# A change to a kernel

A Trainium2 kernel in raw Bass. Each change is traced through the code before it is run; then its result is given, and at the end why.

## The inputs

From the reference program:

~~~python
kernel_name = 'mk_metaformer_d2_conv_nchw128_r2_4f5443'
~~~

The reference program's inputs, by name, type and shape:

~~~text
x: float32 [16, 64, 36, 100]
L0_conv_w_d: float32 [64, 64, 1, 9]
L0_conv_w_u: float32 [64, 64, 1, 9]
L0_conv_w_r: float32 [64, 64, 9, 1]
L0_conv_w_l: float32 [64, 64, 9, 1]
L0_ffn_gate_w: float32 [32, 64]
L0_ffn_gate_b: float32 [32]
L0_ffn_weight1: float32 [32, 65, 256]
L0_ffn_weight2: float32 [32, 257, 64]
L1_conv_w_d: float32 [64, 64, 1, 9]
L1_conv_w_u: float32 [64, 64, 1, 9]
L1_conv_w_r: float32 [64, 64, 9, 1]
L1_conv_w_l: float32 [64, 64, 9, 1]
L1_ffn_W: float32 [64, 64]
L1_ffn_V: float32 [64, 64]
L1_ffn_gamma: float32 [64]
L1_ffn_beta: float32 [64]
~~~

## The kernel

This version passes the check below. Parts that the changes do not touch are left out, as marked.

~~~python
import concourse.bass as bass
from concourse import mybir
from contextlib import ExitStack
B, C, H, W = 16, 64, 36, 100
HB = B // 2
S = H * W
HP, WP = H // 2, W // 2
SLOT = S // 2
HALF = (HB + 1) * SLOT
KT = 9
OFFS = (0, -2, -1, 1, 2)
NO = len(OFFS)
CH_ROWS = 4
CH = CH_ROWS * W
NCH = H // CH_ROWS
RING = 3
E, D1, HID, D2, TOPK = 32, C + 1, 256, 257, 8
NG = 4
TC = 120
NTC = S // TC
EDGE = 2
SPLIT_TAPS = 2 * 2 * NO * 128
SPLIT_LINES = 4 * HB * (WP + 2 * EDGE)
SEG = 30
BODY = 4
EPS_C, EPS_T, EPS_BN = 1e-6, 1e-5, 1e-5
GONE = -3e38
def metaformer(nc, x, conv_w, gate_w, gate_b, weight1, weight2, rnn_w, rnn_v, gamma, beta, out, t_dram, x1_dram, x2_dram):
    fp32 = mybir.dt.float32
    ALU = mybir.AluOpType
    ACT = mybir.ActivationFunctionType
    ds = bass.ds
    with ExitStack() as ctx:
        def sb(name, shape):
            return ctx.enter_context(nc.sbuf_tensor(name, shape, fp32))
        def sem(name):
            return ctx.enter_context(nc.semaphore(name))
        img = sb("img", [128, 2 * HALF])
        with nc.sbuf_tensor("split", [128, SPLIT_TAPS + SPLIT_LINES], mybir.dt.float32r) as split:
            pass
        xl = sb("xl", [128, 2 * S])
        ring = sb("ring", [128, RING * CH])
        sums = sb("sums", [128, RING * CH])
        sq = sb("sq", [128, 2 * CH])
        rstd = sb("rstd", [128, CH])
        pick = sb("pick", [128, 254])
        spread = sb("spread", [128, 5 * 128])
        taps = sb("taps", [128, 4 * NO * 128])
        tt = sums[0:TC, 0:2 * 384]
        pooled = sb("pooled", [D1, B * E])
        ident = sb("ident", [128, 128])
        centre = sb("centre", [128, 128])
        average = sq[:, 0:128]
        gate = sb("gate", [128, 2 * 128])
        gbias = sb("gbias", [128, 1])
# ... lines 56 to 59 left out
        vt = sb("vt", [65, 64])
        wraw_r = sb("wraw_r", [64, 128])
        wbd = sb("wbd", [128, 128])
        gb = sb("gb", [64, 2])
        bns = sb("bns", [128, NG * 2 * NCH * 6])
        bnm = sb("bnm", [128, 16])
        fold = sb("fold", [128, 128])
        warm = sb("warm", [1, 1])
        eps = sb("eps", [128, 5])
        ones = sb("ones", [1, B])
        PS = [ctx.enter_context(nc.psum_tensor(f"ps{i}", [128, 512], fp32)) for i in range(8)]
        def half(buf, h):
            return buf[h * 64:(h + 1) * 64]
# ... lines 73 to 82 left out
        def split_line(h, part):
            n = HB * (WP + 2 * EDGE)
            a = SPLIT_TAPS + (2 * h + part) * n
            return split[:, a:a + n].rearrange("p (b j) -> p b j", b=HB)
        def line_pairs(h, part, d=0):
            return split_line(h, part)[:, :, EDGE + d:EDGE + d + WP]
        slots = img[:, :].rearrange("p (z b t) -> p z b t", z=2, b=HB + 1)
        lh = slots[:, 0, 1, 0:2 * NG * 128]
        def w1_at(e):
            z, b = [(0, 1), (0, 3), (0, 5), (0, 7), (0, 8)][e // 7]
            return slots[0:D1, z, b, (e % 7) * HID:(e % 7 + 1) * HID]
        def w2_at(c, e):
            return slots[:, 1, 1 + 2 * (2 * c + e // 16), (e % 16) * C:(e % 16 + 1) * C]
        def b2_at(e, n=1):
            if e < 16:
                return slots[0:1, 1, 8, e * C:(e + n) * C]
            return xl[0:1, S + 2560 + (e - 16) * C:S + 2560 + (e - 16 + n) * C]
# ... lines 100 to 118 left out
        ln = [Norm(f"ln{i}") for i in range(4)]
# ... lines 120 to 139 left out
        SPREAD = (PS[4], PS[7])
        STEPS = [H - 1, H - 2, W - 1, W - 2]
        LINES0 = [1, H, 2 * H - 1, 2 * H + W - 2]
        STEPS0 = [0, H - 1, 2 * H - 3, 2 * H + W - 4]
        LINES = 2 * H + 2 * W - 4
        assert LINES == LINES0[3] + STEPS[3]
        def nat(t):
            v = t if len(t.shape) == 3 else t.rearrange("b c h w -> b c (h w)")
            return v.rearrange("(h b) c t -> h c b t", h=2)
        def nat_all(t):
            return t.rearrange("b c t -> c b t")
        def rows_view(p, h):
            return img[p[0]:p[1], h * HALF:(h + 1) * HALF].rearrange("p (b r j) -> p b r j", r=H, j=WP)
        def cols_view(p, h):
            return img[p[0]:p[1], h * HALF:(h + 1) * HALF].rearrange("p (b r j) -> p b r j", r=W, j=HP)
        LOW, HIGH, ALL = (0, 64), (64, 128), (0, 128)
        SIDE = (LOW, HIGH)
        def shape_of(k):
            rows = k < 2
            view, n, pairs = (rows_view, H, WP) if rows else (cols_view, W, HP)
            if k % 2 == 0:
                return view, int(rows), (lambda s: s), (lambda s: s + 1), pairs
            return view, int(rows), (lambda s: s * -1 + (n - 1)), (lambda s: s * -1 + (n - 2)), pairs
        def each_step(eng, k, step):
            n, first = STEPS[k], sum(STEPS[:k])
            with eng.Fori(0, n // 2) as j:
                for u in range(2):
                    step(j * 2 + u, [PS[2 * ((first + u) % 2) + h] for h in range(2)])
            if n % 2:
                step(n - 1, [PS[2 * (first % 2) + h] for h in range(2)])
        SRC = [nat(x), nat(x), nat(t_dram), nat(x1_dram)]
        DST = [None, nat(t_dram), nat(x1_dram), nat(x2_dram)]
        EPS = [EPS_C, EPS_T, EPS_C, EPS_T]
        N2 = 2 * NCH
        def index(u, k):
            g, d, v = u
            return g * N2 + (d * N2 + v * NCH + k)
        def ring_use(u, k):
            g, d, v = u
            return g * (N2 // RING) + (d * N2 + v * NCH + k) // RING
        def units_before(u):
            g, d, v = u
            return g * 2 + (2 * d + v)
        def batch(i, u):
            g, d, v = u
            return g * 2 + (2 * d + v) if i != 2 else g * -2 + (HB - 1 - 2 * d - v)
        def pipeline(eng, i, phase, ending=None):
            if i == 1:
                with eng.Fori(0, NG) as g:
                    phase(None, (g, 0, 0))
                    phase((g, 0, 0), (g, 0, 1))
                    phase((g, 0, 1), None)
                    ending(g)
            else:
                phase(None, (0, 0, 0))
                with eng.Fori(0, NG - 1) as g:
                    phase((g, 0, 0), (g, 0, 1))
                    phase((g, 0, 1), (g, 1, 0))
                phase((NG - 1, 0, 0), (NG - 1, 0, 1))
                phase((NG - 1, 0, 1), None)
        def stat_rows(n):
            return n % 4, 2 * (n // 4)
        def token_pieces(k):
            a, b = k * CH, (k + 1) * CH
            if b <= SLOT:
                return [(0, 0, a, CH)]
            if a >= SLOT:
                return [(0, 1, a - SLOT, CH)]
            return [(0, 0, a, SLOT - a), (SLOT - a, 1, 0, b - SLOT)]
        def slot_tokens(z, b, a, m):
            return slots[:, z, ds(b, 1), a:a + m].rearrange("p b t -> p (b t)")
        def whole(b):
            return slots[:, :, ds(b, 1), :].rearrange("p z b t -> p z (b t)")
        spare = slots[:, :, HB, :]
        def own(eng):
            eng.sem_inc(passed, 1)
        NIT = S // (BODY * SEG)
        HIT = NIT // 2
        block = ctx.enter_context(nc.Block())
        def sp_norm(sp, i, meanwhile=None):
            st = ln[i]
            def turn(g, final=False):
# ... lines 222 to 224 left out
                def chunk(t, n):
                    v, k = n // NCH, n % NCH
                    return t[:, :, ds(at[v], 1), k * CH:(k + 1) * CH].rearrange("h c b t -> h c (b t)")
                for n in range(N2):
                    r = n % RING
                    if DST[i] is None:
                        sp.wait_ge(st.centred, g * N2 + (n + 1))
                        own(sp)
                    else:
                        sp.wait_ge(st.summed, g * N2 + (n + 1))
                        sp.dma_start(chunk(DST[i], n), sums[:, r * CH:(r + 1) * CH]).then_inc(st.stored[r], 16)
                    if not final or n + RING < N2:
                        sp.dma_start(ring[:, r * CH:(r + 1) * CH], chunk(SRC[i], n + RING)).then_inc(st.loaded[r], 16)
            for r in range(RING):
                sp.dma_start(ring[:, r * CH:(r + 1) * CH],
                             SRC[i][:, :, batch(i, (0, 0, 0)), r * CH:(r + 1) * CH]).then_inc(st.loaded[r], 16)
            with sp.Fori(0, NG - 1) as g:
                turn(g)
# ... lines 243 to 245 left out
            if DST[i] is not None:
                for r in range(RING):
                    sp.wait_ge(st.stored[r], 16 * NG * (N2 // RING))
        def load_w1(sp, part):
            z, b = [(0, 1), (0, 3), (0, 5), (0, 7), (0, 8)][part]
            e0 = 7 * part
            n = min(7, E - e0)
            sp.dma_start(slots[0:D1, z, b, 0:n * HID].rearrange("p (e h) -> p e h", e=n),
                         weight1[e0:e0 + n].rearrange("e d h -> d e h")).then_inc(ew_dma, 16)
        def load_w2(sp, part):
            c, e0 = part // 2, 16 * (part % 2)
            sp.dma_start(slots[:, 1, 1 + 2 * part, 0:16 * C].rearrange("p (e o) -> p e o", e=16),
                         weight2[e0:e0 + 16, c * 128:(c + 1) * 128, :].rearrange("e p o -> p e o")).then_inc(ew_dma, 16)
        def early_weights(sp):
            sp.wait_ge(ln[1].copied, NG * N2)
            for part in range(1, 4):
                load_w1(sp, part)
                load_w2(sp, part)
            sp.wait_ge(prob_ready, 2 * NG)
            load_w1(sp, 0)
            load_w2(sp, 0)
        def sp_taps(sp, l):
            for q in range(4):
                sp.dma_start(half(wraw, q % 2)[:, (q // 2) * C * KT:(q // 2 + 1) * C * KT],
                             conv_w[4 * l + q].rearrange("o i a b -> o (i a b)")).then_inc(wdma[l], 16)
        @block.sync
        def _(sp):
            sp.dma_start(graw[:, :], gate_w).then_inc(setup_dma, 16)
            for q in range(4):
                sp.dma_start(gbias[q * E:(q + 1) * E, :], gate_b.rearrange("(e a) -> e a", a=1)).then_inc(setup_dma, 16)
            sp_taps(sp, 0)
            sp.dma_start(wraw_r[:, 0:64], rnn_w).then_inc(rdma, 16)
            sp.dma_start(wraw_r[:, 64:128], rnn_v).then_inc(rdma, 16)
            sp.dma_start(gb[:, 0:1], gamma.rearrange("(e a) -> e a", a=1)).then_inc(rdma, 16)
            sp.dma_start(gb[:, 1:2], beta.rearrange("(e a) -> e a", a=1)).then_inc(rdma, 16)
            sp_norm(sp, 0)
            sp_norm(sp, 1, meanwhile=lambda: early_weights(sp))
            sp.wait_ge(pool_read, NG)
            sp.wait_ge(prob_saved, NG)
            load_w1(sp, 4)
            for e0 in (0, 16):
                sp.dma_start(b2_at(e0, 16).rearrange("p (e o) -> p e o", e=16),
                             weight2[e0:e0 + 16, HID:D2, :].rearrange("e p o -> p e o")).then_inc(ew_dma, 16)
            sp_taps(sp, 1)
            sp_norm(sp, 2)
            sp_norm(sp, 3)
            sp.wait_ge(rnn_ready, 1)
            with sp.Fori(0, NIT) as i:
                sp.dma_start(x2b, nat_all(x2_dram)[:, :, ds(i * (BODY * SEG), BODY * SEG)]).then_inc(x2_in, 16)
                sp.wait_ge(added, i * BODY + 2 * BODY)
                sp.dma_start(nat_all(out.rearrange("b c h w -> b c (h w)"))[:, :, ds(i * (BODY * SEG), BODY * SEG)],
                             ob).then_inc(out_st, 16)
            sp.wait_ge(out_st, 16 * (NIT + 1))
        @block.gpsimd
        def _(pool):
            done = [0]
            def alone(ins):
                done[0] += 1
                ins.then_inc(pool_done, 1)
                pool.wait_ge(pool_done, done[0])
            for buf, value in ((ident, 0.0), (average, 0.0), (fold, 0.0), (gate, 0.0), (wbd, 0.0), (taps, 0.0), (ones, 1.0),
                               (pooled, 1.0)):
                alone(pool.memset(buf[:, :], value))
            for n, value in enumerate(EPS + [EPS_BN]):
                alone(pool.memset(eps[:, n:n + 1], value))
            for h in range(2):
                alone(pool.memset(half(average, h)[:, h * 64:(h + 1) * 64], 1.0 / C))
            for base in (0, 64, -64):
                alone(pool.affine_select(out=fold[:, :], in_=fold[:, :], compare_op=ALU.not_equal, fill=0.5, base=base,
                                         pattern=[[-1, 128]], channel_multiplier=1))
            pool.affine_select(out=ident[:, :], in_=ident[:, :], compare_op=ALU.not_equal, fill=1.0, base=0,
                               pattern=[[-1, 128]], channel_multiplier=1).then_inc(consts, 1)
            alone(pool.memset(pick[:, :], 0.0))
            for h in range(2):
                alone(pool.memset(half(pick, h)[:, 126 + h:127 + h], 1.0 / C))
            alone(pool.memset(spread[:, :], 0.0))
            pool.sem_inc(pick_ready, 1)
            for n in range(N2 + 2):
                for h in range(2):
                    q, p = stat_rows(n)
                    part = spread[:, p * 64 + h * 64:p * 64 + (h + 1) * 64]
                    alone(pool.affine_select(out=part, in_=part, compare_op=ALU.not_equal, fill=1.0, base=-(32 * q + p + h),
                                             pattern=[[0, 64]], channel_multiplier=1))
            pool.sem_inc(spread_ready, 1)
            with pool.Fori(0, NG) as g:
                pool.wait_ge(prob_ready, g * 2 + 2)
                own(pool)
                pool.tensor_copy(whole(2 * g), spare).then_inc(prob_saved, 1)
            pool.wait_ge(eo_mm, 1)
            pool.memset(lh, 0.0).then_inc(lh_zero, 1)
            pool.wait_ge(lh_ready, 1)
            pool.tensor_copy(lhg[:, :], lh[:, (NG - 1) * 256:NG * 256]).then_inc(lhg_ready, 1)
            with pool.Fori(0, NG - 1) as g:
                pool.wait_ge(ln[2].summed, g * N2 + N2)
                own(pool)
                pool.tensor_copy(lhg[:, :], lh[:, ds(g * -256 + (NG - 2) * 256, 256)]).then_inc(lhg_ready, 1)
        def pe_taps(pe, l):
            pe.wait_ge(wdma[l], 64)
            wk = wraw.rearrange("p (a i k) -> p a k i", a=2, k=KT)
            for a in range(2):
                for k in range(KT):
                    if a == 1 and k % 4 == 0:
                        pe.wait_ge(wcp[l], k // 4 + 1)
                    last = pe.transpose(PS[4 + k // 4][0:64, (k % 4) * 128:(k % 4 + 1) * 128], wk[:, a, k, :], ident[:, :])
                    if k % 4 == 3 or k == KT - 1:
                        last.then_inc(wtr[l], 1)
        def pe_norm(pe, i, before=None, after=None, ending=None):
            st = ln[i]
            source = sums if DST[i] is not None else ring
            def phase(b, a):
                for n in range(NCH + 2):
                    if a and n < NCH:
                        r = n % RING
                        if before:
                            for m in ((0, 1) if n == 0 else (n + 1,)):
                                if m < NCH:
                                    before(a, m)
                        if i == 0:
                            pe.wait_ge(st.loaded[r], (ring_use(a, n) + 1) * 16)
                        else:
                            pe.wait_ge(st.summed, index(a, n + 1))
                        if n >= RING:
                            pe.wait_ge(st.kept, index(a, n - RING + 1))
                        pe.matmul(PS[r][:, 0:CH], centre[:, :], source[:, r * CH:(r + 1) * CH], start=True, stop=True
                                  ).then_inc(st.centred, 1)
                    if b and n < NCH:
                        if n == 0:
                            pe.wait_ge(st.rstd, units_before(b) + 1)
                        q, p = stat_rows(n)
                        if n >= 2:
                            pe.wait_ge(st.normed, index(b, n - 1))
                        pe.matmul(SPREAD[n % 2][:, 0:CH], spread[32 * q:32 * q + 32, p * 64:p * 64 + 128],
                                  rstd[32 * q:32 * q + 32, :], start=True, stop=True).then_inc(st.spread, 1)
                    if a and n >= 2:
                        m = n - 2
                        q, p = stat_rows(m)
                        c0 = 126 - 32 * q - p
                        j = (a[2] * NCH + m) % 2
                        pe.wait_ge(st.squared, index(a, m + 1))
                        if m == 0 and b:
                            pe.wait_ge(st.std, units_before(b) + 1)
                        pe.matmul(PS[3][:, 0:CH], pick[:, c0:c0 + 128], sq[:, j * CH:(j + 1) * CH],
                                  start=(m == 0), stop=(m == NCH - 1)).then_inc(st.var, 1)
                    if b and n >= 2 and after:
                        after(b, n - 2)
            pipeline(pe, i, phase, ending)
        def pe_rows(pe, l, k):
            def step(s, banks):
                for h in range(2):
                    acc = banks[h][:, 0:HB * WP].rearrange("p (b j) -> p b j", b=HB)
                    def products(tap_part, line_part):
                        for d in OFFS:
                            t0 = (k * NO + d + 2) * 128
                            ins = pe.matmul(acc, taps_part[tap_part][:, t0:t0 + 128], line_pairs(h, line_part, d),
                                            start=(tap_part == line_part == 0 and d == OFFS[0]),
                                            stop=(line_part == 1 and d == OFFS[-1]))
                        return ins
                    pe.wait_ge(hi[l][h], s + LINES0[k])
                    products(0, 0)
                    products(1, 0)
                    pe.wait_ge(lo[l][h], s + LINES0[k])
                    products(0, 1).then_inc(conv[l][h], 1)
            each_step(pe, k, step)
        def pe_columns(pe, l, k):
            view, s0, src, _, pairs = shape_of(k)
            with pe.Fori(0, STEPS[k]) as s:
                at = pe.snap(src(s))
                for h in range(2):
                    acc = PS[h][:, 0:HB * pairs].rearrange("p (b j) -> p b j", b=HB)
                    v = view(ALL, h)
                    pe.wait_ge(state[l][h], s + LINES0[k])
                    for n, d in enumerate(OFFS):
                        lo, hi = max(0, -d), min(pairs, pairs - d)
                        last = pe.matmul(acc[:, :, lo:hi], taps[:, (k * NO + d + 2) * 128:(k * NO + d + 3) * 128],
                                         v[:, s0:s0 + HB, ds(at, 1), lo + d:hi + d].rearrange("p b r j -> p b (r j)"),
                                         start=(n == 0), stop=(n == NO - 1))
                    last.then_inc(conv[l][h], 1)
        def pe_layer(pe, l):
            pe.wait_ge(taps_lo[l], 1)
            pe_rows(pe, l, 0)
            pe_rows(pe, l, 1)
            pe_columns(pe, l, 2)
            pe_columns(pe, l, 3)
        def logits(pe, u, k):
            g, _, v = u
            if v == 0:
                return
            if k >= 2:
                pe.wait_ge(ln[1].taken, g * NCH + (k - 1))
            pe.wait_ge(ln[1].normed, index(u, k + 1))
            for v in range(2):
                last = pe.matmul(PS[5 + k % 2][:, 0:CH], gate[:, v * 128:(v + 1) * 128],
                                 xl[:, v * S + k * CH:v * S + (k + 1) * CH], start=(v == 0), stop=(v == 1))
            last.then_inc(ln[1].mixed, 1)
        def pooling(pe, g):
            for c in range(NTC + 1):
                if c in (0, NTC // 2):
                    pe.wait_ge(prob_ready, g * 2 + (c // (NTC // 2) + 1))
                    own(pe)
                if c < NTC:
                    bank = PS[5 + c % 2]
                    if c >= 2:
                        pe.wait_ge(tt_ready[c % 2], g * (NTC // 2) + c // 2)
                    pe.transpose(bank[0:TC, 0:128], slots[:, c // (NTC // 2), HB, (c % (NTC // 2)) * TC:(c % (NTC // 2) + 1) * TC], ident[:, :])
                    for v in range(2):
                        last = pe.transpose(bank[0:TC, 128 + v * 128:256 + v * 128],
                                            xl[:, v * S + c * TC:v * S + (c + 1) * TC], ident[:, :])
                    last.then_inc(transposed, 1)
                if c >= 1:
                    m = c - 1
                    pe.wait_ge(tt_ready[m % 2], g * (NTC // 2) + (m // 2 + 1))
                    o = (m % 2) * 384
                    for v in range(2):
                        last = pe.matmul(PS[v][:, 0:64], tt[:, o + 128 + v * 128:o + 256 + v * 128],
                                         tt[:, o + v * 64:o + (v + 1) * 64], start=(m == 0), stop=(m == NTC - 1))
                    last.then_inc(pool_mm, 1)
            pe.wait_ge(pool_read, g + 1)
        def mixture(pe, u, k):
            g, d, v = u
            n = v * NCH + k
            if n == 0:
                pe.wait_ge(lhg_ready, g + (d + 1))
            if n >= 2:
                pe.wait_ge(ln[2].summed, index(u, k - 1))
            for o, z, a, m in token_pieces(k):
                last = pe.matmul(PS[5 + n % 2][:, o:o + m], lhg[:, (1 - v) * 128:(2 - v) * 128],
                                 slot_tokens(z, g * -2 + (HB - 2 - 2 * d), a, m), start=True, stop=True)
            last.then_inc(ln[2].mixed, 1)
        def rnn_input(pe, u, k):
            g, _, v = u
            n = v * NCH + k
            if k >= 2:
                pe.wait_ge(ln[3].taken, index(u, k - 1))
            pe.wait_ge(ln[3].normed, index(u, k + 1))
            for o, z, a, m in token_pieces(k):
                last = pe.matmul(PS[5 + k % 2][:, o:o + m], wbd[:, :], slot_tokens(z, g * 2 + v, a, m), start=True, stop=True)
            last.then_inc(ln[3].mixed, 1)
        def fill_input(pe, bank, h, z, t0, s, c0, w, first):
            acc = PS[bank][0:64, 0:SEG * B].rearrange("p (t b) -> p b t", b=B)
            images = img[:, :].rearrange("p (z n) -> p z n", z=2)[:, ds(z, 1), s * SEG:s * SEG + HB * SLOT]
            tok = images.rearrange("p z (b t) -> p (z b) t", b=HB)[:, :, ds(t0 + c0, w)]
            pe.matmul(acc[:, h * HB:(h + 1) * HB, c0:c0 + w], wsc[h], tok, start=first, stop=True, skip_group_check=True)
        @block.tensor
        def _(pe):
# ... lines 490 to 501 left out
            pe.wait_ge(spread_ready, 1)
            pe_norm(pe, 0)
            pe_layer(pe, 0)
            pe.wait_ge(gate_ready, 1)
            pe_norm(pe, 1, after=lambda u, k: logits(pe, u, k), ending=lambda g: pooling(pe, g))
            pe.wait_ge(ew_dma, 16 * 11)
            pv = pooled[:, :].rearrange("p (b e) -> p e b", e=E)
            for e in range(E):
                for c in range(2):
# ... lines 511 to 529 left out
            pe_norm(pe, 2, before=lambda u, k: mixture(pe, u, k))
            pe_layer(pe, 1)
            pe.wait_ge(rnn_w_ready, 1)
            pe_norm(pe, 3, after=lambda u, k: rnn_input(pe, u, k))
            pe.wait_ge(bn_dve, 1)
            pe.matmul(PS[7][:, 0:1], fold[:, :], bnm[:, 0:1], start=True, stop=True).then_inc(bn_pe, 1)
            pe.wait_ge(bn_dve, 2)
            pe.matmul(PS[7][:, 2:3], fold[:, :], bnm[:, 3:4], start=True, stop=True).then_inc(bn_pe, 1)
            pe.wait_ge(bn_dve, 3)
            pe.transpose(PS[7][0:64, 64:128], wrow, ident[0:64, 0:64])
# ... lines 540 to 565 left out
        def split_taps(act, l):
            act.wait_ge(taps_ready[l], 1)
            act.wait_ge(ln[2 * l].normed, NG * N2)
            act.activation(taps_part[0], taps[:, 0:2 * NO * 128], ACT.Copy).then_inc(taps_hi[l], 1)
        def act_relayout(act, l):
            relayout(act, l, 1, lambda o, a: act.activation(o, a, ACT.Copy))
# ... lines 572 to 586 left out
        def act_norm(act, i, copy=False, ending=None):
            st = ln[i]
            def natural(u, k):
                r = k % RING
                if k >= RING or i == 3 and (u[1] or u[2] or not isinstance(u[0], int)) or i == 1 and u[2]:
                    act.wait_ge(st.stored[r], ring_use(u, k) * 16)
                    own(act)
                for h in range(2):
                    for hp in range(2):
                        dst = half(sums, h)[:, r * CH:(r + 1) * CH].rearrange("p (r w) -> p r w", w=W)[:, hp::2, :]
                        src = cols_view(SIDE[hp], h)[:, ds(batch(i, u), 1), :, k * (CH_ROWS // 2):(k + 1) * (CH_ROWS // 2)]
                        last = act.activation(dst, src.rearrange("p b w j -> p j (b w)"), ACT.Copy)
                last.then_inc(st.copied, 1)
            def phase(b, a):
                if not a:
                    return
                for n in range(NCH + 1):
                    if copy and n < NCH:
                        natural(a, n)
                    if n >= 1:
                        m = n - 1
                        j = (a[2] * NCH + m) % 2
                        act.wait_ge(st.kept, index(a, m + 1))
                        if m >= 2:
                            act.wait_ge(st.var, index(a, m - 1))
                        act.activation(sq[:, j * CH:(j + 1) * CH], xl[:, a[2] * S + m * CH:a[2] * S + (m + 1) * CH], ACT.Square
                                       ).then_inc(st.squared, 1)
                if b:
                    act.wait_ge(st.spread, index(b, NCH))
                act.wait_ge(st.var, index(a, NCH))
                act.activation(rstd[:, :], PS[3][:, 0:CH], ACT.Sqrt, bias=eps[:, i:i + 1]).then_inc(st.std, 1)
            pipeline(act, i, phase, ending)
        def take_logits(act, g, k):
            act.wait_ge(ln[1].mixed, g * NCH + (k + 1))
            for o, z, a, m in token_pieces(k):
                last = act.activation(spare[:, z, a:a + m], PS[5 + k % 2][:, o:o + m], ACT.Identity, bias=gbias[:, 0:1])
            last.then_inc(ln[1].taken, 1)
        def route(act, g):
            for k in range(NCH):
# ... lines 626 to 628 left out
            own(act)
            act.activation(whole(2 * g), spare, ACT.Exp, bias=stat[:, 0:1], accum_out=stat[:, 1:2]).then_inc(exp_done, 1)
            sums_stored(act, g)
            for c in range(1, NTC, 2):
# ... lines 633 to 641 left out
        def sums_stored(eng, g):
            for r in range(RING):
                eng.wait_ge(ln[1].stored[r], g * (16 * N2 // RING) + 16 * N2 // RING)
            own(eng)
        def take_transposed(eng, g, c, move):
            eng.wait_ge(transposed, g * NTC + (c + 1))
            if c >= 2:
                eng.wait_ge(pool_mm, g * NTC + (c - 1))
            move(tt[:, (c % 2) * 384:(c % 2 + 1) * 384], PS[5 + c % 2][0:TC, 0:384]).then_inc(tt_ready[c % 2], 1)
        @block.scalar
        def _(act):
            act.wait_ge(setup_dma, 80)
            act.wait_ge(consts, 1)
            act_norm(act, 0)
            split_taps(act, 0)
            act_relayout(act, 0)
            for h in range(2):
                act.wait_ge(state[0][h], LINES)
            act_norm(act, 1, copy=True, ending=lambda g: route(act, g))
            for j in range(2):
                act.wait_ge(hid_mm, j + 1)
                act.activation(hidden[:, j * 512:(j + 1) * 512], PS[j][:, :], ACT.Gelu).then_inc(hid_act, 1)
            act_norm(act, 2)
            split_taps(act, 1)
            act_relayout(act, 1)
            for h in range(2):
                act.wait_ge(state[1][h], LINES)
            for r in range(RING):
                act.wait_ge(ln[2].stored[r], 16 * NG * (N2 // RING))
            act_norm(act, 3, copy=True)
            act.wait_ge(bn_pe, 2)
            act.activation(bnm[0:64, 4:5], PS[7][0:64, 2:3], ACT.Sqrt, bias=eps[0:64, 4:5]).then_inc(bn_std, 1)
            act.wait_ge(rnn_ready, 1)
            act.activation(warm[:, :], ones[0:1, 0:1], ACT.Sigmoid)
            with act.Fori(0, NIT) as i:
                for s in range(BODY):
                    act.wait_ge(added, i * BODY + (s + 1))
                    for t in range(SEG):
                        n = s * SEG + t
                        act.wait_ge(step_mm, n + 1)
                        if n == BODY * SEG - 1:
                            act.sem_clear(step_mm)
                        act.activation(yb[0:64, s, :, t], PS[s % 2][0:64, t * B:(t + 1) * B], ACT.Sigmoid).then_inc(step_y, 1)
# ... lines 685 to 701 left out
        def dve_norm(dve, i, later=None, ending=None):
            st = ln[i]
            def total(u, k):
                r = k % RING
                dve.wait_ge(st.loaded[r], (ring_use(u, k) + 1) * 16)
                if i == 2:
                    if k >= RING or u[1] or u[2]:
                        dve.wait_ge(st.stored[r], ring_use(u, k) * 16)
                    dve.wait_ge(st.mixed, index(u, k + 1))
                    add = PS[5 + (u[2] * NCH + k) % 2][:, 0:CH]
                else:
                    dve.wait_ge(st.copied, index(u, k + 1))
                    add = sums[:, r * CH:(r + 1) * CH]
                dve.tensor_tensor(sums[:, r * CH:(r + 1) * CH], add, ring[:, r * CH:(r + 1) * CH], ALU.add).then_inc(st.summed, 1)
            def keep(u, k):
                c0 = u[2] * S + k * CH
                dve.wait_ge(st.centred, index(u, k + 1))
                dve.tensor_copy(xl[:, c0:c0 + CH], PS[k % RING][:, 0:CH]).then_inc(st.kept, 1)
            def scale(u, k, at):
                c0 = u[2] * S + k * CH
                xc, rs = xl[:, c0:c0 + CH], SPREAD[k % 2][:, 0:CH]
                dve.wait_ge(st.spread, index(u, k + 1))
                if i in (0, 2):
                    for h in range(2):
                        for wp in range(2):
                            dst = rows_view(SIDE[wp], h)[:, ds(at, 1), k * CH_ROWS:(k + 1) * CH_ROWS, :]
                            parity = (lambda t: half(t, h).rearrange("p (r j e) -> p r j e", j=WP, e=2)[:, :, :, wp])
                            last = dve.tensor_tensor(dst.rearrange("p b r j -> p (b r) j"), parity(xc), parity(rs), ALU.mult)
                elif i == 1:
                    last = dve.tensor_tensor(xc, xc, rs, ALU.mult)
                else:
                    for o, z, a, c in token_pieces(k):
                        last = dve.tensor_tensor(slot_tokens(z, batch(i, u), a, c), xc[:, o:o + c], rs[:, o:o + c], ALU.mult)
                last.then_inc(st.normed, 1)
            def phase(b, a):
                if b and i in (0, 2):
                    at = batch(i, b) + 1
                    if not isinstance(b[0], int):
                        at = dve.snap(at)
                else:
                    at = None
                for n in range(NCH + 3):
                    if a and n < NCH and i > 0:
                        total(a, n)
                    if a and 1 <= n <= NCH:
                        keep(a, n - 1)
                    if b and 1 <= n <= NCH:
                        scale(b, n - 1, at)
                    if b and n >= 3 and later:
                        later(b, n - 3)
                if a:
                    dve.wait_ge(st.std, units_before(a) + 1)
                    dve.reciprocal(rstd[:, :], rstd[:, :]).then_inc(st.rstd, 1)
            pipeline(dve, i, phase, ending)
        def dve_route(dve, g):
            dve.wait_ge(ln[1].taken, g * NCH + NCH)
            own(dve)
            dve.max(top8[:, :], spare).then_inc(top_max, 1)
            dve.wait_ge(top_max, g + 1)
            dve.tensor_scalar(stat[:, 0:1], top8[:, 0:1], -1.0, None, ALU.mult).then_inc(top_found, 1)
            other = slots[:, :, 1, :]
            dve.match_replace(other, top8[:, :], spare, GONE).then_inc(replaced, 1)
            dve.wait_ge(exp_done, g + 1)
            own(dve)
            dve.reciprocal(stat[:, 2:3], stat[:, 1:2]).then_inc(inverse, 1)
            dve.wait_ge(replaced, g + 1)
            own(dve)
            def keep_top(z):
                dve.scalar_tensor_tensor(out=spare[:, z], in0=other[:, z], scalar=GONE / 2, in1=whole(2 * g)[:, z],
                                         op0=ALU.is_lt, op1=ALU.mult).then_inc(kept_top, 1)
            def scale(z):
                dve.wait_ge(kept_top, g * 2 + (z + 1))
                if z == 0:
                    dve.wait_ge(inverse, g + 1)
                own(dve)
                dve.tensor_scalar(spare[:, z], spare[:, z], stat[:, 2:3], None, ALU.mult).then_inc(prob_ready, 1)
            keep_top(0)
            scale(0)
            sums_stored(dve, g)
            for c in range(0, NTC, 2):
                take_transposed(dve, g, c, lambda o, a: dve.tensor_copy(o, a))
                if c == 0:
                    keep_top(1)
                if c == 2:
                    scale(1)
        def split_low(dve, l, h, line, after):
            dve.wait_ge(hi[l][h], after)
            dve.wait_ge(state[l][h], after)
            own(dve)
            dve.tensor_tensor(line_pairs(h, 1), line, line_pairs(h, 0), ALU.subtract).then_inc(lo[l][h], 1)
        def dve_rows(dve, l, k):
            target = shape_of(k)[3]
            def step(s, banks):
                at = target(s) if isinstance(s, int) else dve.snap(target(s))
                for h in range(2):
                    acc = banks[h][:, 0:HB * WP].rearrange("p (b j) -> p b j", b=HB)
                    line = rows_view(ALL, h)[:, 1:1 + HB, ds(at, 1), :].rearrange("p b r j -> p b (r j)")
                    dve.wait_ge(conv[l][h], s + (STEPS0[k] + 1))
                    own(dve)
                    dve.scalar_tensor_tensor(out=line_pairs(h, 0), in0=acc, scalar=0.0, in1=line, op0=ALU.max, op1=ALU.add
                                             ).then_inc(hi[l][h], 1)
                    dve.scalar_tensor_tensor(out=line, in0=acc, scalar=0.0, in1=line, op0=ALU.max, op1=ALU.add
                                             ).then_inc(state[l][h], 1)
                    split_low(dve, l, h, line, s + (LINES0[k] + 1))
            each_step(dve, k, step)
        def dve_columns(dve, l, k):
            view, s0, _, target, pairs = shape_of(k)
            with dve.Fori(0, STEPS[k]) as s:
                at = dve.snap(target(s))
                for h in range(2):
                    acc = PS[h][:, 0:HB * pairs].rearrange("p (b j) -> p b j", b=HB)
                    line = view(ALL, h)[:, s0:s0 + HB, ds(at, 1), :].rearrange("p b r j -> p b (r j)")
                    dve.wait_ge(conv[l][h], s + (STEPS0[k] + 1))
                    dve.scalar_tensor_tensor(out=line, in0=acc, scalar=0.0, in1=line, op0=ALU.max, op1=ALU.add
                                             ).then_inc(state[l][h], 1)
        def dve_layer(dve, l):
            dve.wait_ge(ln[2 * l].normed, NG * N2)
            for h in range(2):
                dve.sem_inc(state[l][h], 1)
# ... lines 821 to 833 left out
            dve_columns(dve, l, 2)
            dve_columns(dve, l, 3)
        def bn_take(dve, u, k):
            g, _, v = u
            dve.wait_ge(ln[3].mixed, index(u, k + 1))
            dve.bn_stats(bns[:, ds(g * (N2 * 6) + (v * NCH + k) * 6, 6)], PS[5 + k % 2][:, 0:CH]).then_inc(ln[3].taken, 1)
        @block.vector
        def _(dve):
            dve.wait_ge(consts, 1)
# ... lines 843 to 871 left out
            def link(ins, n):
                ins.then_inc(bn_step, 1)
                dve.wait_ge(bn_step, n)
            dve.wait_ge(ln[3].taken, NG * N2)
            dve.bn_aggr(bnm[:, 0:2], bns[:, :]).then_inc(bn_dve, 1)
            dve.wait_ge(bn_pe, 1)
            link(dve.tensor_tensor(bnm[:, 2:3], bnm[:, 0:1], PS[7][:, 0:1], ALU.subtract), 1)
# ... lines 879 to 884 left out
            link(dve.tensor_tensor(bnm[0:64, 8:9], gb[:, 1:2], bnm[0:64, 7:8], ALU.subtract), 5)
            dve.tensor_scalar(wrow, wraw_r[:, 0:64], bnm[0:64, 6:7], None, ALU.mult).then_inc(bn_dve, 1)
            for h in range(2):
                link(dve.memset(wsc[h], 0.0), 6 + h)
# ... lines 889 to 903 left out
_INS = ['x', 'L0_conv_w_d', 'L0_conv_w_u', 'L0_conv_w_r', 'L0_conv_w_l', 'L0_ffn_gate_w', 'L0_ffn_gate_b', 'L0_ffn_weight1',
        'L0_ffn_weight2', 'L1_conv_w_d', 'L1_conv_w_u', 'L1_conv_w_r', 'L1_conv_w_l', 'L1_ffn_W', 'L1_ffn_V', 'L1_ffn_gamma',
        'L1_ffn_beta']
_OUTS = [((B, C, H, W), 'float32')]
def kernel(**inputs):
# ... lines 909 to 914 left out
    for name in _INS:
        v = _np.ascontiguousarray(inputs[name])
        arrays[f"in_{name}_dram"] = v
        a[name] = nc.dram_tensor(f"in_{name}_dram", v.shape, _mybir.dt.from_np(v.dtype), kind="ExternalInput").ap()
    outs = [nc.dram_tensor(f"out_{i}_dram", shape, _mybir.dt.from_np(_np.dtype(dtype)), kind="ExternalOutput").ap()
            for i, (shape, dtype) in enumerate(_OUTS)]
    scratch = [nc.dram_tensor(f"{n}_dram", (B, C, S), _mybir.dt.float32, kind="Internal").ap() for n in ("t", "x1", "x2")]
# ... lines 922 to 927 left out
~~~

## The check

Each version is built for the chip and then run in the instruction-level simulator with its race detector on. The run must end, and the outputs must be finite and agree with the reference within bounds. A version can fail by a data race, a semaphore race, a deadlock, NaN or inf, wrong values, a read of memory that it has not written, or a refusal by the build. The simulator fills memory that was never written with NaN and refuses most reads of bytes that still belong to an earlier tile. The race detector takes semaphore waits and drains, with what follows from them, as order. Queue order serves between TensorE's matmuls and transposes, except in the row-tile case below; on another engine it does not order a compute instruction's write after an earlier compute instruction's read, whatever the distance. It also counts as data races, when nothing orders them, two engines on one PSUM bank and 32-partition quadrant, reads included; two matmuls from different row tiles of one tiling mode into one bank and quadrant; and two Pool instructions in which different Q7 cores both read or both write the same 16 partitions, the cores being counted from each operand's start partition. A wait on an engine's compute instruction covers its earlier compute instructions. Most reads of SBUF or PSUM bytes last written under another tensor's name are refused, padding included.

## Change 1, to the kernel above

~~~diff
--- before.py
+++ after.py
@@ -42,12 +42,14 @@
         ring = sb("ring", [128, RING * CH])
         sums = sb("sums", [128, RING * CH])
         sq = sb("sq", [128, 2 * CH])
-        rstd = sb("rstd", [128, CH])
+        rstd = sb("rstd", [128, 2 * CH])
         pick = sb("pick", [128, 254])
         spread = sb("spread", [128, 5 * 128])
         taps = sb("taps", [128, 4 * NO * 128])
         tt = sums[0:TC, 0:2 * 384]
-        pooled = sb("pooled", [D1, B * E])
+        pooled_bns = sb("pooled_bns", [128, B * E])
+        pooled = pooled_bns[0:D1, :]
+        bns = pooled_bns[:, 0:NG * 2 * NCH * 6]
         ident = sb("ident", [128, 128])
         centre = sb("centre", [128, 128])
         average = sq[:, 0:128]
@@ -61,7 +63,6 @@
         wraw_r = sb("wraw_r", [64, 128])
         wbd = sb("wbd", [128, 128])
         gb = sb("gb", [64, 2])
-        bns = sb("bns", [128, NG * 2 * NCH * 6])
         bnm = sb("bnm", [128, 16])
         fold = sb("fold", [128, 128])
         warm = sb("warm", [1, 1])
@@ -183,20 +184,29 @@
         def batch(i, u):
             g, d, v = u
             return g * 2 + (2 * d + v) if i != 2 else g * -2 + (HB - 1 - 2 * d - v)
+        SCALE = NCH + 4
+        def behind(n, lag, units):
+            k, j = n - lag, 0
+            while k < 0:
+                k, j = k + NCH, j + 1
+            return units[j], k, (units + (None,))[j + 1]
         def pipeline(eng, i, phase, ending=None):
             if i == 1:
                 with eng.Fori(0, NG) as g:
-                    phase(None, (g, 0, 0))
-                    phase((g, 0, 0), (g, 0, 1))
-                    phase((g, 0, 1), None)
+                    phase(((g, 0, 0), None, None))
+                    phase(((g, 0, 1), (g, 0, 0), None))
+                    phase((None, (g, 0, 1), (g, 0, 0)))
+                    phase((None, None, (g, 0, 1)))
                     ending(g)
             else:
-                phase(None, (0, 0, 0))
+                last = NG - 1
+                phase(((0, 0, 0), None, None))
+                phase(((0, 0, 1), (0, 0, 0), None))
                 with eng.Fori(0, NG - 1) as g:
-                    phase((g, 0, 0), (g, 0, 1))
-                    phase((g, 0, 1), (g, 1, 0))
-                phase((NG - 1, 0, 0), (NG - 1, 0, 1))
-                phase((NG - 1, 0, 1), None)
+                    phase(((g, 1, 0), (g, 0, 1), (g, 0, 0)))
+                    phase(((g, 1, 1), (g, 1, 0), (g, 0, 1)))
+                phase((None, (last, 0, 1), (last, 0, 0)))
+                phase((None, None, (last, 0, 1)))
         def stat_rows(n):
             return n % 4, 2 * (n // 4)
         def token_pieces(k):
@@ -352,42 +362,46 @@
         def pe_norm(pe, i, before=None, after=None, ending=None):
             st = ln[i]
             source = sums if DST[i] is not None else ring
-            def phase(b, a):
-                for n in range(NCH + 2):
-                    if a and n < NCH:
-                        r = n % RING
+            def phase(units):
+                for n in range(NCH):
+                    u, k, prev = behind(n, 0, units)
+                    if u:
+                        r = k % RING
                         if before:
-                            for m in ((0, 1) if n == 0 else (n + 1,)):
+                            for m in ((0, 1) if k == 0 else (k + 1,)):
                                 if m < NCH:
-                                    before(a, m)
+                                    before(u, m)
                         if i == 0:
-                            pe.wait_ge(st.loaded[r], (ring_use(a, n) + 1) * 16)
+                            pe.wait_ge(st.loaded[r], (ring_use(u, k) + 1) * 16)
                         else:
-                            pe.wait_ge(st.summed, index(a, n + 1))
-                        if n >= RING:
-                            pe.wait_ge(st.kept, index(a, n - RING + 1))
+                            pe.wait_ge(st.summed, index(u, k + 1))
+                        if k >= RING or prev:
+                            pe.wait_ge(st.kept, index(u, k - RING + 1))
                         pe.matmul(PS[r][:, 0:CH], centre[:, :], source[:, r * CH:(r + 1) * CH], start=True, stop=True
                                   ).then_inc(st.centred, 1)
-                    if b and n < NCH:
-                        if n == 0:
-                            pe.wait_ge(st.rstd, units_before(b) + 1)
-                        q, p = stat_rows(n)
-                        if n >= 2:
-                            pe.wait_ge(st.normed, index(b, n - 1))
-                        pe.matmul(SPREAD[n % 2][:, 0:CH], spread[32 * q:32 * q + 32, p * 64:p * 64 + 128],
-                                  rstd[32 * q:32 * q + 32, :], start=True, stop=True).then_inc(st.spread, 1)
-                    if a and n >= 2:
-                        m = n - 2
-                        q, p = stat_rows(m)
+                    u, k, prev = behind(n, SCALE, units)
+                    if u:
+                        q, p = stat_rows(k)
+                        if k == 0:
+                            pe.wait_ge(st.rstd, units_before(u) + 1)
+                        if k >= 2 or prev:
+                            pe.wait_ge(st.normed, index(u, k - 1))
+                        pe.matmul(SPREAD[(u[2] * NCH + k) % 2][:, 0:CH], spread[32 * q:32 * q + 32, p * 64:p * 64 + 128],
+                                  rstd[32 * q:32 * q + 32, u[2] * CH:(u[2] + 1) * CH], start=True, stop=True
+                                  ).then_inc(st.spread, 1)
+                    u, k, prev = behind(n, 3, units)
+                    if u:
+                        q, p = stat_rows(k)
                         c0 = 126 - 32 * q - p
-                        j = (a[2] * NCH + m) % 2
-                        pe.wait_ge(st.squared, index(a, m + 1))
-                        if m == 0 and b:
-                            pe.wait_ge(st.std, units_before(b) + 1)
+                        j = (u[2] * NCH + k) % 2
+                        pe.wait_ge(st.squared, index(u, k + 1))
+                        if k == 0 and prev:
+                            pe.wait_ge(st.std, units_before(u))
                         pe.matmul(PS[3][:, 0:CH], pick[:, c0:c0 + 128], sq[:, j * CH:(j + 1) * CH],
-                                  start=(m == 0), stop=(m == NCH - 1)).then_inc(st.var, 1)
-                    if b and n >= 2 and after:
-                        after(b, n - 2)
+                                  start=(k == 0), stop=(k == NCH - 1)).then_inc(st.var, 1)
+                    u, k, prev = behind(n, SCALE + 2, units)
+                    if u and after:
+                        after(u, k, prev)
             pipeline(pe, i, phase, ending)
         def pe_rows(pe, l, k):
             def step(s, banks):
@@ -426,7 +440,7 @@
             pe_rows(pe, l, 1)
             pe_columns(pe, l, 2)
             pe_columns(pe, l, 3)
-        def logits(pe, u, k):
+        def logits(pe, u, k, prev):
             g, _, v = u
             if v == 0:
                 return
@@ -471,14 +485,13 @@
                 last = pe.matmul(PS[5 + n % 2][:, o:o + m], lhg[:, (1 - v) * 128:(2 - v) * 128],
                                  slot_tokens(z, g * -2 + (HB - 2 - 2 * d), a, m), start=True, stop=True)
             last.then_inc(ln[2].mixed, 1)
-        def rnn_input(pe, u, k):
-            g, _, v = u
-            n = v * NCH + k
-            if k >= 2:
+        def rnn_input(pe, u, k, prev):
+            n = u[2] * NCH + k
+            if k >= 2 or prev:
                 pe.wait_ge(ln[3].taken, index(u, k - 1))
             pe.wait_ge(ln[3].normed, index(u, k + 1))
             for o, z, a, m in token_pieces(k):
-                last = pe.matmul(PS[5 + k % 2][:, o:o + m], wbd[:, :], slot_tokens(z, g * 2 + v, a, m), start=True, stop=True)
+                last = pe.matmul(PS[5 + n % 2][:, o:o + m], wbd[:, :], slot_tokens(z, batch(3, u), a, m), start=True, stop=True)
             last.then_inc(ln[3].mixed, 1)
         def fill_input(pe, bank, h, z, t0, s, c0, w, first):
             acc = PS[bank][0:64, 0:SEG * B].rearrange("p (t b) -> p b t", b=B)
@@ -503,7 +516,7 @@
             pe_norm(pe, 0)
             pe_layer(pe, 0)
             pe.wait_ge(gate_ready, 1)
-            pe_norm(pe, 1, after=lambda u, k: logits(pe, u, k), ending=lambda g: pooling(pe, g))
+            pe_norm(pe, 1, after=lambda *at: logits(pe, *at), ending=lambda g: pooling(pe, g))
             pe.wait_ge(ew_dma, 16 * 11)
             pv = pooled[:, :].rearrange("p (b e) -> p e b", e=E)
             for e in range(E):
@@ -530,7 +543,7 @@
             pe_norm(pe, 2, before=lambda u, k: mixture(pe, u, k))
             pe_layer(pe, 1)
             pe.wait_ge(rnn_w_ready, 1)
-            pe_norm(pe, 3, after=lambda u, k: rnn_input(pe, u, k))
+            pe_norm(pe, 3, after=lambda *at: rnn_input(pe, *at))
             pe.wait_ge(bn_dve, 1)
             pe.matmul(PS[7][:, 0:1], fold[:, :], bnm[:, 0:1], start=True, stop=True).then_inc(bn_pe, 1)
             pe.wait_ge(bn_dve, 2)
@@ -588,7 +601,7 @@
             st = ln[i]
             def natural(u, k):
                 r = k % RING
-                if k >= RING or i == 3 and (u[1] or u[2] or not isinstance(u[0], int)) or i == 1 and u[2]:
+                if k >= RING or u[1] or u[2]:
                     act.wait_ge(st.stored[r], ring_use(u, k) * 16)
                     own(act)
                 for h in range(2):
@@ -597,24 +610,24 @@
                         src = cols_view(SIDE[hp], h)[:, ds(batch(i, u), 1), :, k * (CH_ROWS // 2):(k + 1) * (CH_ROWS // 2)]
                         last = act.activation(dst, src.rearrange("p b w j -> p j (b w)"), ACT.Copy)
                 last.then_inc(st.copied, 1)
-            def phase(b, a):
-                if not a:
-                    return
-                for n in range(NCH + 1):
-                    if copy and n < NCH:
-                        natural(a, n)
-                    if n >= 1:
-                        m = n - 1
-                        j = (a[2] * NCH + m) % 2
-                        act.wait_ge(st.kept, index(a, m + 1))
-                        if m >= 2:
-                            act.wait_ge(st.var, index(a, m - 1))
-                        act.activation(sq[:, j * CH:(j + 1) * CH], xl[:, a[2] * S + m * CH:a[2] * S + (m + 1) * CH], ACT.Square
+            def phase(units):
+                for n in range(NCH):
+                    u, k, prev = behind(n, 0, units)
+                    if u and copy:
+                        natural(u, k)
+                    u, k, prev = behind(n, 2, units)
+                    if u:
+                        j = (u[2] * NCH + k) % 2
+                        act.wait_ge(st.kept, index(u, k + 1))
+                        if k >= 2 or prev:
+                            act.wait_ge(st.var, index(u, k - 1))
+                        act.activation(sq[:, j * CH:(j + 1) * CH], xl[:, u[2] * S + k * CH:u[2] * S + (k + 1) * CH], ACT.Square
                                        ).then_inc(st.squared, 1)
-                if b:
-                    act.wait_ge(st.spread, index(b, NCH))
-                act.wait_ge(st.var, index(a, NCH))
-                act.activation(rstd[:, :], PS[3][:, 0:CH], ACT.Sqrt, bias=eps[:, i:i + 1]).then_inc(st.std, 1)
+                    u, k, prev = behind(n, 3, units)
+                    if u and k == NCH - 1:
+                        act.wait_ge(st.var, index(u, NCH))
+                        act.activation(rstd[:, u[2] * CH:(u[2] + 1) * CH], PS[3][:, 0:CH], ACT.Sqrt, bias=eps[:, i:i + 1]
+                                       ).then_inc(st.std, 1)
             pipeline(act, i, phase, ending)
         def take_logits(act, g, k):
             act.wait_ge(ln[1].mixed, g * NCH + (k + 1))
@@ -719,7 +732,7 @@
                 dve.tensor_copy(xl[:, c0:c0 + CH], PS[k % RING][:, 0:CH]).then_inc(st.kept, 1)
             def scale(u, k, at):
                 c0 = u[2] * S + k * CH
-                xc, rs = xl[:, c0:c0 + CH], SPREAD[k % 2][:, 0:CH]
+                xc, rs = xl[:, c0:c0 + CH], SPREAD[(u[2] * NCH + k) % 2][:, 0:CH]
                 dve.wait_ge(st.spread, index(u, k + 1))
                 if i in (0, 2):
                     for h in range(2):
@@ -733,25 +746,29 @@
                     for o, z, a, c in token_pieces(k):
                         last = dve.tensor_tensor(slot_tokens(z, batch(i, u), a, c), xc[:, o:o + c], rs[:, o:o + c], ALU.mult)
                 last.then_inc(st.normed, 1)
-            def phase(b, a):
-                if b and i in (0, 2):
-                    at = batch(i, b) + 1
-                    if not isinstance(b[0], int):
-                        at = dve.snap(at)
-                else:
-                    at = None
-                for n in range(NCH + 3):
-                    if a and n < NCH and i > 0:
-                        total(a, n)
-                    if a and 1 <= n <= NCH:
-                        keep(a, n - 1)
-                    if b and 1 <= n <= NCH:
-                        scale(b, n - 1, at)
-                    if b and n >= 3 and later:
-                        later(b, n - 3)
-                if a:
-                    dve.wait_ge(st.std, units_before(a) + 1)
-                    dve.reciprocal(rstd[:, :], rstd[:, :]).then_inc(st.rstd, 1)
+            def phase(units):
+                at = {}
+                for u in units[1:]:
+                    if u and i in (0, 2):
+                        at[u[1:]] = batch(i, u) + 1 if isinstance(u[0], int) else dve.snap(batch(i, u) + 1)
+                for n in range(NCH):
+                    u, k, _ = behind(n, 0, units)
+                    if u and i > 0:
+                        total(u, k)
+                    u, k, _ = behind(n, 1, units)
+                    if u:
+                        keep(u, k)
+                    u, k, _ = behind(n, SCALE + 1, units)
+                    if u:
+                        scale(u, k, at.get(u[1:]))
+                    u, k, _ = behind(n, SCALE + 3, units)
+                    if u and later:
+                        later(u, k)
+                    u, k, _ = behind(n, 4, units)
+                    if u and k == NCH - 1:
+                        r0 = rstd[:, u[2] * CH:(u[2] + 1) * CH]
+                        dve.wait_ge(st.std, units_before(u) + 1)
+                        dve.reciprocal(r0, r0).then_inc(st.rstd, 1)
             pipeline(dve, i, phase, ending)
         def dve_route(dve, g):
             dve.wait_ge(ln[1].taken, g * NCH + NCH)
@@ -834,9 +851,10 @@
             dve_columns(dve, l, 2)
             dve_columns(dve, l, 3)
         def bn_take(dve, u, k):
-            g, _, v = u
+            g, d, v = u
             dve.wait_ge(ln[3].mixed, index(u, k + 1))
-            dve.bn_stats(bns[:, ds(g * (N2 * 6) + (v * NCH + k) * 6, 6)], PS[5 + k % 2][:, 0:CH]).then_inc(ln[3].taken, 1)
+            dve.bn_stats(bns[:, ds(g * (N2 * 6) + (d * N2 + v * NCH + k) * 6, 6)], PS[5 + (v * NCH + k) % 2][:, 0:CH]
+                         ).then_inc(ln[3].taken, 1)
         @block.vector
         def _(dve):
             dve.wait_ge(consts, 1)
~~~

### Trace

1. Hunks in order.
- `rstd` becomes 2 x 400 columns. `bns` moves into `pooled_bns` with `pooled`.
- `SCALE = 13` and `behind` appear. `pipeline` passes three units per phase.
- `pe_norm`: centred to PS[0..2], spread to PS[4]/PS[7], var to PS[3], `after` at lag 15.
- `logits` and `rnn_input` take `prev`. `rnn_input` picks its bank by v*9+k.
- `natural`: simpler condition for the `stored` wait.
- ACT: Square at lag 2, Sqrt at lag 3 into half v of `rstd`.
- DVE: spread bank by v*9+k, keep at lag 1, reciprocal at lag 4, scale at lag 14, `later` at lag 16.
- `bn_take`: offset gains d, bank follows v*9+k.

2. Space and names. `rstd` adds 1600 bytes per partition and the lost `bns` frees 432*4 = 1728, so the net is -128. `bns` spans 432 of 512 columns. The last `bn_take` (g=2, d=1, v=1, k=8) starts at 216+(18+9+8)*6 = 426 and ends at 432. `bn_aggr` reads exactly 0:432, all written by `bn_stats` under the name `pooled_bns`. The printed `pooled` reads come from PE before norm 2, and `bn_stats` waits on `mixed` from PE after them. The alias holds.

3. `behind` by hand. Lag 13: n=0 gives -13, -4, 5 with j=2; n=3 gives k=8; n=4 gives k=0, j=1; n=8 gives k=4. Lag 16: n=0 gives k=2, j=2; n=7 gives k=0, j=1. Does j overflow? It is at most 2, and the appended None serves j+1=3. `prev` is false at j=2 even where a unit existed, but there k is 5 or more (lag 13) or 3 or more (lag 15), so the `k >= 2` arm gives the wait.

4. Unit sequence for i != 1. Heads: (0,0,0), (0,0,1), then (g,1,0), (g,1,1) for g=0..2, which are units 2 to 7. With g=1, the phase holds units 4, 3, 2. The tail holds (None,7,6) and (None,None,7), and lag 16 ends at n=6 with k=8. For i=1, four phases drain both units before `ending`. No chunk is dropped or doubled.

5. PS[0..2]. Centred waits `kept` at index(u,k-RING+1), which covers the chunk three earlier; for k=0 with `prev` that is index-2, chunk 6 of the previous unit. At a new g in norm 1 `prev` is None, but PE's last var waited `squared`, whose ACT instruction waited `kept`. Ordered.

6. PS[3]. ACT reads it by Sqrt for unit w-1 at n=2; PE starts var(w,0) at n=3. `pe.wait_ge(st.std, units_before(u))` needs exactly w stds, thus that of w-1. For a fresh g the `rstd` wait of the last unit implies its std. No bank clash.

7. PS[4]/PS[7]. For v=1,k=0 the number is 9, so PS[7]; two back is 7, also PS[7]. For v=0,k=0 two back is 16, PS[4]. `normed` is waited at index(u,k-1), which covers index-2. DVE picks the same bank. The first spread after a new g follows logits, which waited all of `normed`.

8. `rstd` halves. Sqrt of w overwrites the half of w-2. Spread(w-2,8) sits at n=3 of phase P, and var(w,8) at n=2 of phase P+1. ACT waits `var` at index(w,9), a PE instruction that follows those spreads, so the reads are covered. The reciprocal waits `std`, spread k=0 waits `rstd`. Spreads of w-1 in flight read the other columns.

9. `xl`: keep(w,k) overwrites what scale(w-2,k) read, both on DVE, and queue order does not excuse a write after a read. Is there a semaphore path? keep waits centred(w,k). For k=0, PE has earlier passed spread(w-2,4), which waited `normed` over chunks 0..2. For k=4, spread(w-2,8) at n=3 covered chunks up to 6. For k=5, spread(w-1,0) at n=4 covered chunk 7. For k=8, spread(w-1,1) at n=5 covered chunk 8. The path exists for each k. The Square reads of w-2 are ordered through std and rstd.

10. `sums` in norms 1 and 3: natural(w,k) overwrites what centred three chunks back reads. The Square moved from lag 1 to lag 2, so before natural(n) ACT has waited `kept` only to n-3. That is precisely the needed chunk: natural(5) needs 2, and Square(2) sat at n=4. At a unit's k=0, Square(6) was at n=8. The `stored` wait covers the DMA; heads beyond the first all have u[1] or u[2] set, and norm 1 at a new g has `sums_stored`. In norm 2, DVE has waited centred(k-2) before total(k).

11. `sq`: j=(v*9+k)%2, with `var` waited at index(u,k-1). For a new unit with `prev`, k=0 waits over chunk 7 of the old one, which has the same parity. Correct.

12. PS[5]/PS[6]. rnn_input and bn_take both use v*9+k; `taken` at index(u,k-1) covers the chunk two back. Mixture at n=0,1 lacks a `summed` wait, yet centred(8) of the previous unit waited `summed` at index(u,9), which includes both bank reads.

13. `img`. In norm 2, scale for G=1 writes slots 6 and 5; mixture of G=0 read slot 6 earlier on PE, before the spread that scale waits for. In norm 3, scale writes slot batch(u) after its own naturals, through std; naturals of later units read other slots. The dict `at` is keyed by (d,v), distinct within each phase.

14. Deadlock, steady iteration m. DVE scale (lag 14) needs the spread from PE iteration m-1. PE spread needs normed at lag 15, from DVE m-1; `after` at lag 15 likewise, and `taken` at lag 17 from DVE m-1. ACT Sqrt at n=2 needs PE n=2, whose squared(8) was ACT n=1. Reciprocal at DVE n=3, spread k=0 at PE n=4. In norm 1, logits k=2 at phase 3, n=8 waits `taken` while ACT, finished with phase work at n=2, is in `route`. No cycle.

15. Partly left out: route, dve_layer, turn, relayout; nothing printed makes them depend on the old lags. Two `snap` values per DVE phase instead of one raise register use slightly. No fault was found. The riskiest access is natural's write to `sums`, where the slack fell to zero; `act.wait_ge(st.kept, index(u, k + 1))` at lag 2 closes it. The forecast is a pass.

Verdict before the run: it passes the check (chance of passing: 86 in 100).

### Result

The version passed the check.

## Why change 1 passed

A near version read memory that it had not written, or went out of bounds:

~~~text
RuntimeError: Attempt to read data for sbuf tensor pooled_bns (id: 16) accessed memory that's partially uninitialized
~~~

From that version to this one:

~~~diff
--- before.py
+++ after.py
@@ -487,11 +487,10 @@
             last.then_inc(ln[2].mixed, 1)
         def rnn_input(pe, u, k, prev):
-            g, _, v = u
-            n = v * NCH + k
+            n = u[2] * NCH + k
             if k >= 2 or prev:
                 pe.wait_ge(ln[3].taken, index(u, k - 1))
             pe.wait_ge(ln[3].normed, index(u, k + 1))
             for o, z, a, m in token_pieces(k):
-                last = pe.matmul(PS[5 + n % 2][:, o:o + m], wbd[:, :], slot_tokens(z, g * 2 + v, a, m), start=True, stop=True)
+                last = pe.matmul(PS[5 + n % 2][:, o:o + m], wbd[:, :], slot_tokens(z, batch(3, u), a, m), start=True, stop=True)
             last.then_inc(ln[3].mixed, 1)
         def fill_input(pe, bank, h, z, t0, s, c0, w, first):
@@ -853,7 +852,7 @@
             dve_columns(dve, l, 3)
         def bn_take(dve, u, k):
-            g, _, v = u
+            g, d, v = u
             dve.wait_ge(ln[3].mixed, index(u, k + 1))
-            dve.bn_stats(bns[:, ds(g * (N2 * 6) + (v * NCH + k) * 6, 6)], PS[5 + (v * NCH + k) % 2][:, 0:CH]
+            dve.bn_stats(bns[:, ds(g * (N2 * 6) + (d * N2 + v * NCH + k) * 6, 6)], PS[5 + (v * NCH + k) % 2][:, 0:CH]
                          ).then_inc(ln[3].taken, 1)
         @block.vector
~~~

The easiest place to break was the indexing of units with d = 1. Before, the unit passed to `later` and `after` always had d = 0, so `g, _, v = u` was enough. Now `phase(((g, 1, 1), (g, 1, 0), (g, 0, 1)))` puts (g,1,0) in second place. At `SCALE + 3` = 16 it reaches `bn_take` for k = 0 and 1 (n = 7, 8). At lag 15 it reaches `rnn_input` for k = 0 to 2 (n = 6 to 8).

`d * N2` puts the two statistics at (g+1)*108 and (g+1)*108+6. Without d they fall on g*108 and g*108+6. Columns 108:120, 216:228 and 324:336 then get no statistic. Partitions 0 to 64 of them hold the earlier `pooled` bytes (its memset to 1.0 covers `pooled_bns[0:D1, :]`), but no printed line writes partitions 65 to 127 there, while `dve.bn_aggr(bnm[:, 0:2], bns[:, :])` reads 0:432. That fits the near run's message, which names `pooled_bns` as partially uninitialized; that this instruction is the reader is likely, since the message names no instruction. The rule is the check's: a version can fail by a read of memory that it has not written.

`batch(3, u)` likewise adds 2*d, so k = 0 to 2 of (g,1,0) read slot 2g+2 instead of 2g. What that slot error would give alone was not run.

On a chip. No chip run of this version is shown, and a pass in the simulator leaves that open.

The trace in hindsight. The forecast was right. Step 2 decided it in part: it applied the offset with d and got the extent 432, but did not list which d = 1 chunks reach `bn_take`. No step checked the slot in `rnn_input`.

Step 2 is false in "The last `bn_take` (g=2, d=1, v=1, k=8)": the tail passes (3,0,1), and 324 + 17*6 = 426 gives the same start. The other recounted lags, banks and waits agree with the code.

Step 14's route and step 15's dve_layer, turn and relayout rest partly on left-out lines; the pass settles them for the simulator, along with the two `snap` values per phase. No second fault was named.

To carry over. When a pipeline is deepened so that a consumer first receives units with a nonzero component it used to discard, recompute each buffer offset and slot for those units, and check that the writes still tile the whole range read later.
